# A change to a kernel

A Trainium2 kernel in raw Bass for eight cores. Each change is traced through the code before it is run; then its result is given, and at the end why.

## The inputs

From the reference program:

~~~python
kernel_name = 'mk_macaron_d2_jaxref_r8_62f761'
~~~

The reference program's inputs, by name, type and shape, before any split over the cores:

~~~text
L0_attn_x: float32 [4, 512, 128]
L0_attn_qkv_w: float32 [3072, 128]
L0_attn_out_w: float32 [128, 1024]
L0_attn_bias_p: float32 [16, 1, 1]
L0_attn_bias_a: float32 [16, 1, 1]
L0_attn_rope_freqs: float32 [32]
L0_ffn_gate_w: float32 [32, 128]
L0_ffn_gate_b: float32 [32]
L0_ffn_w1: float32 [32, 129, 512]
L0_ffn_w2: float32 [32, 513, 128]
L1_attn_Wq: float32 [128, 128]
L1_attn_Wk: float32 [128, 128]
L1_attn_Wv: float32 [128, 128]
L1_attn_Wo: float32 [128, 128]
L1_ffn_w_gate: float32 [352, 128]
L1_ffn_w_up: float32 [352, 128]
L1_ffn_w_down: float32 [128, 352]
~~~

## The kernel

This version passes the check below. Parts that the changes do not touch are left out, as marked.

~~~python
import math
from contextlib import ExitStack
import numpy as np
import concourse.bass as bass
from concourse import mybir
F32 = mybir.dt.float32
I32 = mybir.dt.int32
F32R = mybir.dt.float32r
ALU = mybir.AluOpType
ACT = mybir.ActivationFunctionType
AX = mybir.AxisListType
NCORES = 8
P = 128
B, S, D = 4, 512, 128
TB = S // P
TO = TB // 2
SO = TO * P
OWN = ((0, 3), (1, 2))
KEYS = (2 * P, 4 * P)
E, H1 = 32, 512
NJ = 4
NR = E // NJ
NC1 = H1 // P
LN_EPS = 1e-5
I4, BLK = 352, 16
I4P = 384
GR = 88
BIG = 3.0e38
WIN = S + 3 * P
NU = 8
SLOPES = [2.0 ** (-0.5 * (h + 1)) for h in range(16)]
def at(e, sem, value):
    if value <= 0:
        return
    e.wait_ge(sem, value)
class Chain:
    def __init__(self, e, sem):
        self.e, self.sem, self.n = e, sem, 0
    def __call__(self, ins):
        ins.then_inc(self.sem, 1)
        self.n += 1
        self.e.wait_ge(self.sem, self.n)
def build(nc, a, out):
    ctx = ExitStack()
    with ctx:
        def sb(name, shape, dt=F32):
            return ctx.enter_context(nc.sbuf_tensor(name, shape, dt))
        def sem(name):
            return ctx.enter_context(nc.semaphore(name))
# ... lines 50 to 71 left out
        CT = gat[:, 2, :].rearrange("p (t m) -> p t m", t=TB)
        scr = sb("scr", [P, 6, 512])
        SS = sb("SS", [P, 2, S])
        qcos = sb("qcos", [P, S])
        RB = sb("RB", [P, TB, P])
        cosT = sb("cosT", [P, S])
        sinT = sb("sinT", [P, S])
        dist = sb("dist", [P, WIN])
        Dm = sb("Dm", [P, KEYS[0] + KEYS[1]])
        parity = sb("parity", [P, 2])
# ... lines 82 to 95 left out
        PS = ctx.enter_context(nc.psum_tensor("PS", [P, 8, 512], F32))
        phase1, phase2 = ExitStack(), ExitStack()
        def own(stack, name, shape, dt=F32):
            return stack.enter_context(nc.sbuf_tensor(name, shape, dt))
# ... lines 100 to 114 left out
        PT0_odd = own(phase2, "PT0_odd", [P, 2, 4, S])
        QS0, KH0, KL0 = (QS0_even, QS0_odd), (KH0_even, KH0_odd), (KL0_even, KL0_odd)
        EARLY_V = 4
        def V0(n):
            v = W1[:, 16 * WIN + n * S:16 * WIN + (n + 1) * S] if n < EARLY_V else gat[:, 0, :]
            return v.rearrange("p (k m) -> p k m", k=4)
        LOW = (low_bits[:, 0, :], low_bits[:, 1, :])
        COSP = (qcos[:, :], kcs[:, 0, :])
        SINP = (gat[:, 3, :], kcs[:, 1, :])
        HIGH = (scr[:, 5, :], gat[:, 1, :])
        OT = gat[:, 2, :]
        PP = scr[:, 0:4, :]
        RS = scr[:, 4, :]
# ... lines 128 to 176 left out
        def end_stage(e):
            e.drain().then_inc(s_bar, 1)
        def wait_stage(e, k):
            at(e, s_bar, 5 * k)
        def barrier(e, k):
            end_stage(e)
            wait_stage(e, k)
        XN_BEFORE = (0, 4, 8, 12, 16, 20)
        def ln_dve(e, ch, l, src, tiles):
            ln_stats(e, ch, l, src, tiles)
            ln_apply(e, src, range(tiles))
        def ln_stats(e, ch, l, src, tiles):
            for t in range(tiles):
                last = e.bn_stats(st[:, t, :], src[:, t, :])
            last.then_inc(s_st, 1)
            e.wait_ge(s_st, l + 1)
            for t in range(tiles):
                last = e.bn_aggr(mv[:, t, :], st[:, t, :])
            last.then_inc(s_ln, 1)
            e.wait_ge(s_std, l + 1)
            ch(e.reciprocal(rstd[:, 0:tiles], std[:, 0:tiles]))
        def ln_apply(e, src, tiles):
            for t in tiles:
                e.tensor_scalar(xn[:, t, :], src[:, t, :], mv[:, t, 0:1], rstd[:, t:t + 1], ALU.subtract, ALU.mult).then_inc(s_xn, 1)
        def ln_table(e, l):
            e.activation(warm[:, l:l + 1], eps[:, 0:1], ACT.Sqrt)
        def ln_act(e, l, tiles):
            e.wait_ge(s_ln, l + 1)
            e.activation(std[:, 0:tiles], mv[:, 0:tiles, 1], ACT.Sqrt, bias=eps[:, 0:1]).then_inc(s_std, 1)
            e.activation(warm[:, 6 + l:7 + l], eps[:, 0:1], ACT.Silu if l in (3, 5) else ACT.Exp)
            wait_stage(e, l)
        def keep_warm(e, bank, count):
            for _ in range(count):
                e.matmul(PS[:, bank, 0:P], ident[:, :], ident[:, :], start=True, stop=True)
        def xt_pe(e, l, k):
            for t in range(TB):
                e.wait_ge(s_xn, XN_BEFORE[l] + t + 1)
                last = e.transpose(PS[:, 0, t * P:(t + 1) * P], xn[:, t, :], ident[:, :])
            last.then_inc(s_tp, 1)
        def xt_act(e, k):
            e.wait_ge(s_tp, k + 1)
            e.activation(xT[:, :], PS[:, 0, :], ACT.Copy).then_inc(s_xT, 1)
        WARM_LN, WARM_COPY, WARM_TOP8, WARM_QUANT, WARM_H, WARM_STEP = 8, 4, 14, (22, 14), (28, 10), 3
        def moe_pe(e, r, k):
            if r == 1:
                keep_warm(e, 2, WARM_LN)
            xt_pe(e, 2 * r, k)
            if r == 0:
                e.wait_ge(s_gw, 1)
            else:
                keep_warm(e, 2, WARM_COPY)
            e.wait_ge(s_xT, k + 1)
            e.matmul(PS[:, 4, :], gwTp[:, :], xT[:, :], start=True, stop=True).then_inc(s_lg, 1)
            if r == 0:
                e.wait_ge(s_ldb, 16)
                e.wait_ge(s_sl1, 1)
            e.matmul(PS[:, 1, :], sel1[:, :], b1p, start=True, stop=False, skip_group_check=True)
            e.matmul(PS[:, 3, 0:D], sel1[:, :], b2p, start=True, stop=False, skip_group_check=True)
            if r == 1:
                keep_warm(e, 2, WARM_TOP8)
            e.wait_ge(s_C, r + 1)
            for t in range(TB):
                last = e.transpose(PS[:, 5, t * P:(t + 1) * P], prob[:, t * P:(t + 1) * P], ident[:, :])
            last.then_inc(s_ctp, 1)
            keep_warm(e, 2, WARM_COPY)
            e.wait_ge(s_CT, r + 1)
            for t in range(TB):
                last = e.matmul(PS[:, 6, 0:P], xn[:, t, :], CT[:, t, :], start=(t == 0), stop=(t == TB - 1))
            last.then_inc(s_mps, 1)
            e.wait_ge(s_mT, r + 1)
            for g in range(NR):
                e.wait_ge(s_w1[g], 16 * (r + 1))
                for j in range(NJ):
                    last = e.matmul(PS[32 * j:32 * j + NR, 1, :], mTm[:, j, NR * g:NR * g + NR], w1_sb[:, NJ * g + j, :],
                                    start=False, stop=(g == NR - 1), skip_group_check=True)
            last.then_inc(s_h, 1)
            e.wait_ge(s_hg, r + 1)
            for c in range(NC1):
                last = e.transpose(PS[:, 2, c * P:(c + 1) * P], hsb[:, c::NC1], ident[:, :])
            last.then_inc(s_htp, 1)
            e.wait_ge(s_hT, r + 1)
            for g in range(NR):
                if r == 0 and g >= NR // 2:
                    keep_warm(e, 7, WARM_COPY)
                e.wait_ge(s_w2[g], 16 * (r + 1))
                for c in range(NC1):
                    for j in range(NJ):
                        last = e.matmul(PS[32 * j:32 * j + NR, 3, 0:D], hTm[:, c, j, NR * g:NR * g + NR],
                                        w2_sb[:, NJ * g + j, c, :], start=False, stop=(g == NR - 1 and c == NC1 - 1),
                                        skip_group_check=True)
            last.then_inc(s_ops, 1)
            e.wait_ge(s_o, r + 1)
            for t in range(TB):
                last = e.matmul(PS[:, 7, t * P:(t + 1) * P], prob[:, t * P:(t + 1) * P], o_sb[:, :], start=True, stop=True,
                                skip_group_check=True)
            last.then_inc(s_y0, 1)
            if r == 1:
                prep_pe(e)
        def moe_act(e, r, k):
# ... lines 276 to 279 left out
            e.wait_ge(s_ctp, r + 1)
            e.activation(gat[:, 2, :], PS[:, 5, :], ACT.Copy).then_inc(s_CT, 1)
            if r == 0:
                prep_act(e)
            e.wait_ge(s_h, r + 1)
            e.activation(hsb, PS[:, 1, :], ACT.Gelu).then_inc(s_hg, 1)
            if r == 0:
                e.wait_ge(s_pc, 1)
                e.wait_ge(s_abs, 1)
                for h in range(16):
                    e.activation(T0[:, h, :], dist[:, :], ACT.Ln, bias=1.0, scale=acol[:, h:h + 1]).then_inc(s_log, 1)
            e.wait_ge(s_ops, r + 1)
            e.activation(o_sb[:, :], PS[:, 3, 0:D], ACT.Copy).then_inc(s_o, 1)
            ln_table(e, 2 * r + 1)
            if r == 1:
                prep_copies(e)
        s_pc, s_abs = sem("attn0_bias_scales_ready"), sem("distances_ready")
        def table(e, h):
            e.wait_ge(s_log, h + 1)
            e.tensor_scalar(T0[:, h, :], T0[:, h, :], pcol[:, h:h + 1], None, ALU.mult).then_inc(s_tab, 1)
        def moe_dve(e, ch, r):
            ln_dve(e, ch, 2 * r, x, TB)
# ... lines 302 to 313 left out
            ch(e.max(top[:, :], prob))
            e.tensor_scalar(col[:, 0:1], top[:, 0:1], -1.0, None, ALU.mult).then_inc(s_nm, 1)
            e.match_replace(rest, top[:, :], prob, BIG)
            e.wait_ge(s_ex, r + 1)
# ... lines 318 to 349 left out
        MAGIC = 1.5 * 2.0 ** 22
        def quant_scale(e, ch, src, sc, ri):
            ch(e.tensor_reduce(sc, src, AX.X, ALU.max, apply_absolute_value=True))
            ch(e.tensor_scalar(sc, sc, 1.0 / 6.0, 1e-12, ALU.mult, ALU.max))
            ch(e.reciprocal(ri, sc))
        def quant_magic(e, ch, src, ri, xs, ex, m):
            ch(e.scalar_tensor_tensor(xs, src, 1.0 - 2.0 ** -22, ri, ALU.mult, ALU.mult))
            ch(e.tensor_scalar(ex, xs.bitcast(I32), 0x7F800000, None, ALU.bitwise_and))
            return e.tensor_scalar(m, ex.bitcast(F32), 1.0, MAGIC, ALU.max, ALU.mult)
        def bc(sc, nb):
            return sc.unsqueeze(2).broadcast_to([sc.shape[0], nb, BLK])
        def blocks(v):
            return v.rearrange("p (n k) -> p n k", k=BLK)
        def weight_operands(rows, nb):
            n = nb * BLK
            return q8_sc[0:rows, 0:nb], q8_ri[0:rows, 0:nb], q8_xs[0:rows, 0:n], q8_e[0:rows, 0:n], q8_m[0:rows, 0:n]
        def weight_scale(e, ch, w, rows, nb):
            sc, ri, xs, ex, m = weight_operands(rows, nb)
            quant_scale(e, ch, blocks(w), sc, ri)
            ch(quant_magic(e, ch, blocks(w), bc(ri, nb), blocks(xs), blocks(ex.bitcast(I32)), blocks(m)))
        def weight_round(e, ch, w, rows, nb):
            sc, ri, xs, ex, m = weight_operands(rows, nb)
            ch(e.tensor_tensor(xs, xs, m, ALU.add))
            ch(e.tensor_tensor(xs, xs, m, ALU.subtract))
            e.tensor_tensor(blocks(w), blocks(xs), bc(sc, nb), ALU.mult).then_inc(s_wq, 1)
        def gate_up(half):
            return wraw[0:GR, 4 * half:4 * half + 4, :].rearrange("p j d -> p (j d)"), GR, 4 * D // BLK
        def down_weight():
            return wdraw, P, I4 // BLK
# ... lines 379 to 384 left out
        UT = (TB // 2, TO // 2)
        def q_operands(r, kind, p):
            nt = UT[r]
            if kind == "x":
                src = dst = blocks(xn[:, nt * p:nt * p + nt, :].rearrange("p t d -> p (t d)"))
                n = nt * D
            else:
                src = blocks(f_h[:, p, 0:nt, :].rearrange("p t i -> p (t i)"))
                dst = f_hq[:, p, 0:nt, 0:I4].rearrange("p t (n k) -> p t n k", k=BLK)
                n = nt * I4
            return src, dst, [v[:, p, 0:n] for v in (q_xs, q_e, q_m)], [v[:, p, 0:n // BLK] for v in (q_sc, q_ri)]
        def quant_round(e, ch, r, kind, p):
# ... lines 397 to 400 left out
            if kind == "x":
                return e.tensor_tensor(dst, blocks(xs), bc(sc, nb), ALU.mult).then_inc(s_qx, 1)
            nt = UT[r]
            xb = blocks(xs).rearrange("p (t n) k -> p t n k", t=nt)
# ... lines 405 to 408 left out
        def banks(r, p, first):
            return slice(first, first + 2) if UT[r] == 2 else slice(first + p, first + p + 1)
        def h_tile(r, p, k):
            return TB * r + UT[r] * p + k
        def h_parts(r, p, k):
            return r + 1 if p == 0 else UT[0] * r + k + 1
# ... lines 415 to 455 left out
        def fp4_act(e, r, l):
            nt = UT[r]
            ln_act(e, l, 2 * nt)
            for p in range(2):
                n = 2 * r + p
                e.wait_ge(s_fxt, n + 1)
                e.activation(xT[:, nt * p * P:nt * (p + 1) * P], PS[:, 0, 0:nt * P], ACT.Copy).then_inc(s_fxT, 1)
                e.wait_ge(s_ga, n + 1)
                e.activation(f_sg[:, p, 0:nt, :], PS[:, banks(r, p, 2), 0:I4], ACT.Silu).then_inc(s_sg, 1)
# ... lines 465 to 471 left out
        def fp4_dve(e, ch, r, l, src_x):
            nt = UT[r]
            def scale(kind, p):
                src, dst, (xs, ex, mm), (sc, ri) = q_operands(r, kind, p)
                quant_scale(e, ch, src, sc, ri)
                return quant_magic(e, ch, src, bc(ri, sc.shape[-1]), blocks(xs), blocks(ex.bitcast(I32)), blocks(mm))
# ... lines 478 to 486 left out
            for p in range(2):
# ... lines 488 to 492 left out
                if p == 0:
                    scale("h", p).then_inc(s_q1, 1)
                else:
                    ch(scale("h", p))
# ... lines 497 to 505 left out
        def fp4_pool(e, ch, r):
            e.wait_ge(s_q1, r + 1)
            quant_round(e, ch, r, "h", 0)
        BOTH = ("scores_in_psum", "scores_ready", "exp_ready", "recip_ready", "recip_spread", "probsT_in_psum",
                "probsT_ready", "rsum_in_psum", "rsum_ready", "v_ready", "out_in_psum", "outT_ready", "y_in_psum")
        ONLY = (("q_in_psum", "k_in_psum", "v_in_psum", "q_rotated", "k_rotated", "q_ready", "k_ready", "q_high", "k_high",
                 "q_low", "k_low", "q_stacked", "k_stacked", "first_q0_masked", "first_q1_masked"),
                ("q_in_psum", "k_in_psum", "v_in_psum", "all_v_ready", "q_high", "k_high", "q_low", "k_low", "q_masked",
                 "probsT_ready_dve"))
        QK = ("q", "k")
        STACKED = (4 * 16, 8 * 16)
        names = {(w, n): sem(f"a{w}_{n}") for w in (0, 1) for n in BOTH + ONLY[w]}
        def g_(w, n):
            return names[(w, n)]
        HB = (2, 4)
        NB = (8, 4)
        QT = (TB, TO)
        def width(w, u):
            return S if w == 0 else KEYS[u % TO]
        def v_bank(n):
            return (2, 3, 6, 7)[n] if n < EARLY_V else 4
        PV_AT, RSUMS_AT, RSUMS_COPY_AT, OUT_AT, Y_AT = (3, 3, 6, 6), 5, 6, 0, 2
        T_LAG, EVAC_LAG = 1, 2
        PT = ((PT0_even, PT0_odd), (PT1[:, 0], PT1[:, 1]))
        LAST = tuple((((0, n // 2, 6), (n // 2, n, 4))) for n in (S, SO))
        RBW = (RB, RB1)
        DVE_EVAC = ((), (1, 5))
        def qk1_bank(n, k):
            if k == 0:
                half = (0, 0, SO, SO)[n]
                return PS[:, (5, 6, 6, 5)[n], half:half + SO]
            return PS[:, (4, 2, 4, 7)[n], :]
        def score_bank(w, U):
            return U % 2 if w == 0 or U < NU else (0, 1, 4)[U % 3]
        def wait_evac(e, w, U):
            if U < 0:
                return
            n, u = divmod(U, NU)
            late = DVE_EVAC[w]
            if u in late:
                e.wait_ge(g_(w, "probsT_ready_dve"), n * len(late) + late.index(u) + 1)
            else:
                e.wait_ge(g_(w, "probsT_ready"), n * (NU - len(late)) + sum(v not in late for v in range(u + 1)))
        def evac(e, w, n, u):
            e.wait_ge(g_(w, "probsT_in_psum"), n * NU + u + 1)
            at(e, g_(w, "out_in_psum"), n - 1)
            h, qt = u // QT[w], u % QT[w]
            nk = width(w, u) // P
            dst = PT[w][n % 2][:, h, 0:nk, qt * P:(qt + 1) * P]
            src = PS[:, 2 + u % 2, 0:nk * P].rearrange("p (k m) -> p k m", k=nk)
            if u in DVE_EVAC[w]:
                e.tensor_copy(dst, src).then_inc(g_(w, "probsT_ready_dve"), 1)
            else:
                e.activation(dst, src, ACT.Copy).then_inc(g_(w, "probsT_ready"), 1)
        def wait_stacked(e, k, n):
            at(e, g_(0, QK[k] + "_stacked"), n * STACKED[k])
        K_FIRST = PT0_odd[:, 0, 0, :]
        def q_first(h):
            return PT0_odd[:, 0, 1 + h, :]
        def att_pe(e, w):
            def scores(n, u):
                U = n * NU + u
                bank = score_bank(w, U)
                if w == 1 and U == NU:
                    e.wait_ge(g_(1, "k_low"), 3)
                else:
                    at(e, g_(w, "scores_ready"), U - 1 if w == 0 or U < NU else U - 2)
                h, qt = u // QT[w], u % QT[w]
                q0 = qt * P
                if w == 0 and n == 0:
                    if u == 0:
                        e.wait_ge(g_(0, "k_ready"), 1)
                    if qt == 0:
                        e.wait_ge(g_(0, ("first_q0_masked", "first_q1_masked")[h]), 1)
                    last = e.matmul(PS[:, bank, :], q_first(h)[:, q0:q0 + P], K_FIRST, start=True, stop=True)
                elif w == 0:
                    if u == 0:
                        for k in range(2):
                            wait_stacked(e, k, n)
                    lhs = QS0[n % 2][:, h, q0:q0 + P]
                    e.matmul(PS[:, bank, :], lhs, KH0[n % 2][:, h, :], start=True, stop=False)
                    last = e.matmul(PS[:, bank, :], lhs, KL0[n % 2][:, h, :], start=False, stop=True)
                else:
                    if n == 0 or u == 0:
                        e.wait_ge(g_(1, "q_masked"), h + 1 if n == 0 else 4 + n)
                    wd_ = width(1, u)
                    last = e.matmul(PS[:, bank, 0:wd_], QP1[:, n, h, q0:q0 + P], K4[:, n, 0:wd_], start=True, stop=True)
                last.then_inc(g_(w, "scores_in_psum"), 1)
            def proj(n, k):
                if k == 0:
                    at(e, g_(0, "v_ready"), n - 2)
                else:
                    at(e, g_(0, "rsum_ready"), n - 3)
                at(e, g_(0, QK[k] + "_rotated"), n)
                e.matmul(PS[:, 4 + k, :], wqkv[:, n, k, :], xT[:, :], start=True, stop=True).then_inc(g_(0, QK[k] + "_in_psum"), 1)
            def v_proj(n):
                if n >= EARLY_V:
                    e.wait_ge(g_(0, "q_rotated"), min(n + 3, NB[0]))
                for t in range(TB):
                    last = e.matmul(PS[:, v_bank(n), t * P:(t + 1) * P], xT[:, t * P:(t + 1) * P], wqkv[:, n, 2, :], start=True, stop=True,
                                    skip_group_check=True)
                last.then_inc(g_(0, "v_in_psum"), 1)
            def proj1(n, k):
                if (n, k) in ((2, 1), (3, 0)):
                    e.wait_ge(g_(1, QK[k] + "_low"), 1)
                rhs = (xTo, xT)[k]
                e.matmul(qk1_bank(n, k), wqk1[:, k, n, :], rhs[:, :], start=True, stop=True)\
                    .then_inc(g_(1, QK[k] + "_in_psum"), 1)
            def probs_t(n, u):
                U = n * NU + u
                wait_evac(e, w, U - 2)
                if w == 1 and n == 0:
                    keep_warm(e, 2 + u % 2, WARM_STEP)
                e.wait_ge(g_(w, "exp_ready"), U + 1)
                for k in range(width(w, u) // P):
                    last = e.transpose(PS[:, 2 + u % 2, k * P:(k + 1) * P], PP[:, u % 4, k * P:(k + 1) * P], ident[:, :])
                last.then_inc(g_(w, "probsT_in_psum"), 1)
            def pv(n, k):
                if k == 0:
                    wait_evac(e, w, (n + 1) * NU - 1)
                    if DVE_EVAC[w]:
                        wait_evac(e, w, n * NU + DVE_EVAC[w][-1])
                    e.wait_ge(g_(w, "v_ready"), n + 1)
                    at(e, g_(w, "outT_ready"), n)
                    if (w, n) == (1, 0):
                        e.wait_ge(g_(1, "q_low"), 3)
                M = P // HB[w]
                q0, q1 = (0, S) if w == 0 else (0 if k * P < KEYS[0] else P, SO)
                for h in range(HB[w]):
# ... lines 635 to 639 left out
            def rsums(n):
                e.wait_ge(g_(w, "recip_spread"), n + 1)
                at(e, g_(w, "rsum_ready"), n)
                if w == 0:
                    e.wait_ge(g_(0, "k_rotated"), min(n + 4, NB[0]))
                else:
                    e.wait_ge(g_(1, "q_low"), 4)
                for t in range(QT[w]):
                    last = e.transpose(PS[:, 5, t * P:(t + 1) * P], RBW[w][:, t, :], ident[:, :])
                last.then_inc(g_(w, "rsum_in_psum"), 1)
            def y(n):
                e.wait_ge(g_(w, "outT_ready"), n + 1)
                if (w, n) == (1, 0):
                    e.wait_ge(g_(1, "k_low"), 4)
                y_tiles(n, range(QT[w]))
            def y_tiles(n, tiles):
                rhs = wo1[:, n, :] if w == 1 else wo0[:, n, :]
                for t in tiles:
                    last = e.matmul(PS[:, 7, t * P:(t + 1) * P], OT[:, t * P:(t + 1) * P], rhs,
                                    start=(n == 0 and t == 0), stop=(n == NB[w] - 1), skip_group_check=True)
                last.then_inc(g_(w, "y_in_psum"), 1)
            N = NB[w]
            if w == 0:
                keep_warm(e, 7, 10)
                xt_pe(e, 1, 1)
                keep_warm(e, 7, WARM_COPY)
                e.wait_ge(s_ldq, 16)
                e.wait_ge(s_xT, 2)
                proj(0, 1)
                proj(0, 0)
                v_proj(0)
                v_proj(1)
                proj(1, 1)
                v_proj(2)
                v_proj(3)
                proj(1, 0)
            else:
                keep_warm(e, 7, WARM_LN)
                xt_pe(e, 4, 3)
                keep_warm(e, 7, WARM_COPY)
                e.wait_ge(s_ld1, 16 * 6)
# ... lines 681 to 690 left out
                last.then_inc(g_(1, "v_in_psum"), 1)
                proj1(3, 1)
            scores(0, 0)
            scores(0, 1)
            done = 2
            if w == 0:
                e.wait_ge(g_(0, "v_ready"), EARLY_V)
                e.wait_ge(s_ldo, 16)
            else:
                proj1(2, 1)
                proj1(3, 0)
                e.wait_ge(g_(1, "k_low"), 2)
                e.wait_ge(g_(1, "all_v_ready"), 1)
            for n in range(N):
                for u in range(NU):
                    ahead = n * NU + u + (3 if w == 1 and n * NU + u >= NU - 2 else 2)
                    while done <= min(ahead, N * NU - 1):
                        scores(done // NU, done % NU)
                        done += 1
                    if w == 0:
                        if u in (0, 2) and n + 2 < N:
                            proj(n + 2, 1 if u == 0 else 0)
                        if u == 7 and n >= EARLY_V:
                            v_proj(n)
                    for k in range(4):
                        if n >= 1 and u == PV_AT[k]:
                            pv(n - 1, k)
                    if n >= 1 and u == RSUMS_AT:
                        rsums(n - 1)
# ... lines 720 to 728 left out
            for i, (q0, q1, bank) in enumerate(LAST[w]):
                for u in (max(v for v in range(NU) if v % QT[w] < q1 // P), *DVE_EVAC[w]):
                    wait_evac(e, w, (N - 1) * NU + u)
                e.wait_ge(g_(w, "v_ready"), N)
                e.wait_ge(g_(w, "outT_ready"), N - 1)
                M = P // HB[w]
# ... lines 735 to 746 left out
        SCALED = (2, 3)
        def scaled_buffer(w):
            return lambda U: (SS, SS1)[w][:, U % SCALED[w], :]
        def att_act(e, w):
            N = NB[w]
            scaled = scaled_buffer(w)
            def exps(n, u):
                U = n * NU + u
                e.wait_ge(g_(w, "scores_ready"), U + 1)
                at(e, g_(w, "probsT_in_psum"), U - 3)
                wd_ = width(w, u)
                e.activation(PP[:, u % 4, 0:wd_], scaled(U)[:, 0:wd_], ACT.Exp, bias=nmax[:, u % 4:u % 4 + 1],
                             scale=-1.0, accum_out=sums[:, u % 4:u % 4 + 1]).then_inc(g_(w, "exp_ready"), 1)
            def rsums(n):
                e.wait_ge(g_(w, "rsum_in_psum"), n + 1)
                at(e, g_(w, "outT_ready"), n)
                e.activation(RS[:, 0:QT[w] * P], PS[:, 5, 0:QT[w] * P], ACT.Copy).then_inc(g_(w, "rsum_ready"), 1)
            def v_copy(n):
                if n > EARLY_V:
                    e.wait_ge(g_(0, "out_in_psum"), n)
                e.wait_ge(g_(0, "v_in_psum"), n + 1)
                e.activation(V0(n).rearrange("p k m -> p (k m)"), PS[:, v_bank(n), :], ACT.Copy).then_inc(g_(0, "v_ready"), 1)
            def high(n, k):
                e.wait_ge(g_(0, QK[k] + "_ready"), n + 1)
                wait_stacked(e, k, n - 1)
                if k == 1:
                    at(e, g_(0, "scores_in_psum"), (n - 1) * NU)
                e.activation(HIGH[k].bitcast(F32R), COSP[k], ACT.Copy).then_inc(g_(0, QK[k] + "_high"), 1)
            def high1(n, k):
                e.wait_ge(g_(1, QK[k] + "_in_psum"), (1, 3, 3, 4)[n] if k == 0 else (1, 2, 4, 4)[n])
                if k == 0:
                    if n == 2:
                        e.wait_ge(g_(1, "q_low"), 2)
                    e.activation(Q4[:, n, :].bitcast(F32R), qk1_bank(n, 0), ACT.Copy, scale=qscale[:, n:n + 1])\
                        .then_inc(g_(1, "q_high"), 1)
                else:
                    e.activation(K4[:, n, :], qk1_bank(n, 1), ACT.Copy).then_inc(g_(1, "k_high"), 1)
            if w == 0:
                xt_act(e, 1)
                v_copy(0)
                v_copy(1)
                e.wait_ge(g_(0, "q_ready"), 1)
                e.activation(q_first(1), COSP[0], ACT.Copy, scale=parity[:, 1:2]).then_inc(g_(0, "first_q1_masked"), 1)
                v_copy(2)
                v_copy(3)
                high(1, 1)
            else:
                xt_act(e, 3)
                for n, k in ((0, 1), (0, 0), (1, 1)):
                    high1(n, k)
                e.wait_ge(g_(1, "v_in_psum"), 1)
                e.activation(V1[:, :, :].rearrange("p t m -> p (t m)"), PS[:, 3, :], ACT.Copy).then_inc(g_(1, "all_v_ready"), 1)
                high1(1, 0)
            for n in range(N):
                for u in range(NU):
# ... lines 802 to 806 left out
                        high1(2 + u // 4, (u - 1) % 3)
                    if u == RSUMS_COPY_AT and n >= 1:
                        rsums(n - 1)
                    if w == 0:
                        if u == 0 and n > EARLY_V:
                            v_copy(n - 1)
                        for m, k in {0: {2: ((1, 0),), 5: ((2, 1),)}, 1: {0: ((2, 0),), 5: ((3, 1),), 7: ((3, 0),)}}\
                                .get(n, {5: ((n + 2, 1),), 7: ((n + 2, 0),)}).get(u, ()):
                            if m < N:
                                high(m, k)
            for u in range(NU - EVAC_LAG, NU):
                evac(e, w, N - 1, u)
                if w == 0 and u == NU - 2:
                    v_copy(N - 1)
            rsums(N - 1)
        def add(e, n, k):
            e.wait_ge(g_(0, QK[k] + "_rotated"), n + 1)
            e.tensor_tensor(K_FIRST if (n, k) == (0, 1) else COSP[k], COSP[k], SINP[k], ALU.add).then_inc(g_(0, QK[k] + "_ready"), 1)
        def low(e, n, k):
            e.wait_ge(g_(0, QK[k] + "_high"), n)
            wait_stacked(e, k, n - 1)
            e.tensor_tensor(LOW[k], COSP[k], HIGH[k], ALU.subtract).then_inc(g_(0, QK[k] + "_low"), 1)
        def att_dve(e, ch, w):
            N = NB[w]
            ns = SCALED[w]
            scaled = scaled_buffer(w)
            def recip(n, u):
                e.reciprocal(rsum[:, n % 2, u:u + 1], sums[:, u % 4:u % 4 + 1]).then_inc(g_(w, "recip_ready"), 1)
            def step(n, u):
                U = n * NU + u
                e.wait_ge(g_(w, "scores_in_psum"), U + 1)
                if U >= ns:
                    e.wait_ge(g_(w, "exp_ready"), U - ns + 1)
                    recip((U - ns) // NU, (U - ns) % NU)
                wd_ = width(w, u)
                if w == 0:
                    h, qt = u // TB, u % TB
                    u0 = 3 * P - P * qt
                    e.wait_ge(s_tab, 2 * n + h + 1)
                    bias, scale = T0[:, 2 * n + h, u0:u0 + wd_], -0.125
                else:
                    h, o = u // TO, u % TO
                    c0 = KEYS[0] * o
                    bias, scale = Dm[:, c0:c0 + wd_], -SLOPES[4 * n + h]
                e.tensor_tensor_reduce(scaled(U)[:, 0:wd_], PS[:, score_bank(w, U), 0:wd_], bias, scale=scale, scalar=BIG, op0=ALU.add,
                                       op1=ALU.min, accum_out=nmax[:, u % 4:u % 4 + 1]).then_inc(g_(w, "scores_ready"), 1)
            def out_t(n):
                e.wait_ge(g_(w, "out_in_psum"), n + 1)
                e.wait_ge(g_(w, "rsum_ready"), n + 1)
                at(e, g_(w, "y_in_psum"), n)
                wd_ = QT[w] * P
                e.tensor_tensor(OT[:, 0:wd_], PS[:, 6, 0:wd_], RS[:, 0:wd_], ALU.mult).then_inc(g_(w, "outT_ready"), 1)
            def rope(n, k, part):
                if part == 0:
                    e.wait_ge(g_(0, QK[k] + "_in_psum"), n + 1)
                    if (n, k) == (1, 0):
                        e.wait_ge(g_(0, "first_q1_masked"), 1)
                    at(e, g_(0, QK[k] + "_low"), n - 1)
                    e.tensor_tensor(COSP[k], PS[:, 4 + k, :], cosT[:, :], ALU.mult)
                elif part == 1:
                    e.tensor_tensor(SINP[k][0:64, :], PS[64:128, 4 + k, :], sinT[64:128, :], ALU.mult)
                else:
                    e.tensor_tensor(SINP[k][64:128, :], PS[0:64, 4 + k, :], sinT[0:64, :], ALU.mult)\
                        .then_inc(g_(0, QK[k] + "_rotated"), 1)
            def low1(n, k):
                e.wait_ge(g_(1, QK[k] + "_high"), n + 1)
                if k == 1:
                    e.tensor_tensor(K4[64:128, n, :], qk1_bank(n, 1)[64:128, :], K4[64:128, n, :].bitcast(F32), ALU.subtract)\
                        .then_inc(g_(1, "k_low"), 1)
                else:
                    for r0 in (32, 96):
                        last = e.scalar_tensor_tensor(Q4[r0:r0 + 32, n, :], qk1_bank(n, 0)[r0:r0 + 32, :], qscale[r0:r0 + 32, n:n + 1],
                                                      Q4[r0:r0 + 32, n, :], ALU.mult, ALU.subtract)
                    last.then_inc(g_(1, "q_low"), 1)
            def mask_first():
                e.wait_ge(g_(1, "q_low"), 1)
                for h in range(4):
                    e.tensor_scalar(QP1[:, 0, h, :], Q4[:, 0, :], hmask4[:, h:h + 1], None, ALU.mult).then_inc(g_(1, "q_masked"), 1)
            if w == 0:
                ln_dve(e, ch, 1, x, TB)
                wait_stage(e, 1)
                for k in (1, 0):
                    for part in range(3):
                        rope(0, k, part)
                    add(e, 0, k)
                e.wait_ge(g_(0, "q_ready"), 1)
                e.tensor_scalar(q_first(0), COSP[0], parity[:, 0:1], None, ALU.mult).then_inc(g_(0, "first_q0_masked"), 1)
                for part in range(3):
                    rope(1, 1, part)
                add(e, 1, 1)
            else:
                ln_dve(e, ch, 4, x, TB)
                wait_stage(e, 4)
                e.wait_ge(s_xT, 4)
                xt3, xo3 = xT[:, :].rearrange("p (t m) -> p t m", t=TB), xTo[:, :].rearrange("p (t m) -> p t m", t=TO)
                ch(e.tensor_scalar(xo3, xt3[:, 1:3, :], mine[:, 1:2], None, ALU.mult))
                e.scalar_tensor_tensor(xo3, xt3[:, 0::3, :], mine[:, 0:1], xo3, ALU.mult, ALU.add).then_inc(s_xTo, 1)
                low1(0, 1)
                low1(0, 0)
                mask_first()
            for n in range(N):
                for u in range(NU):
                    step(n, u)
                    if w == 0:
                        if n == 0 and u < 2:
                            for part in ((0,), (1, 2))[u]:
                                rope(1, 0, part)
                        k_at = 3 if n == 0 else 2
                        for k, part in {k_at: ((1, 0), (1, 1), (1, 2)), 4: ((0, 0), (0, 1)), 5: ((0, 2),)}.get(u, ()):
                            if n + 2 < N:
                                rope(n + 2, k, part)
                    if w == 1:
                        split = {0: (1, 1), 1: (1, 0), 2: (2, 0), 3: (2, 1), 5: (3, 0), 6: (3, 1)}
# ... lines 920 to 929 left out
            for u in range(NU - ns, NU):
                e.wait_ge(g_(w, "exp_ready"), (N - 1) * NU + u + 1)
                recip(N - 1, u)
            out_t(N - 2)
# ... lines 934 to 945 left out
        def att_pool(e, ch, w):
            N = NB[w]
            def spread(n):
                e.wait_ge(g_(w, "recip_ready"), (n + 1) * NU)
                at(e, g_(w, "rsum_in_psum"), n)
                shape = [P, QT[w], HB[w], P // HB[w]]
                e.tensor_tensor(RBW[w][:, :, :].rearrange("p t (h m) -> p t h m", h=HB[w]),
                                rsum[:, n % 2, 0:NU].rearrange("p (h t) -> p t h", t=QT[w]).unsqueeze(3).broadcast_to(shape),
                                one[:, 0:1].unsqueeze(2).unsqueeze(3).broadcast_to(shape), ALU.mult).then_inc(g_(w, "recip_spread"), 1)
            def masks(n):
                e.wait_ge(g_(1, "q_low"), n + 1)
                shape = [P, 4, SO]
                e.tensor_tensor(QP1[:, n, :, :], Q4[:, n, :].unsqueeze(1).broadcast_to(shape),
                                hmask4[:, :].unsqueeze(2).broadcast_to(shape), ALU.mult).then_inc(g_(1, "q_masked"), 1)
            if w == 0:
                low(e, 1, 1)
                add(e, 1, 0)
                low(e, 1, 0)
            else:
                ch(e.memset(VS1[:, :, :, :, :], 0.0))
                e.wait_ge(g_(1, "all_v_ready"), 1)
                for n in range(N):
                    e.tensor_copy(VS1[:, n, :, :, 0:8],
                                  V1[:, :, 32 * n:32 * n + 32].rearrange("p k (j d) -> p k j d", j=4)).then_inc(g_(1, "v_ready"), 1)
                    if n == 0:
                        masks(1)
# ... lines 972 to 981 left out
            spread(N - 1)
        def stacks(e, n, k, part):
            src = (HIGH[k], LOW[k])[part]
            e.wait_ge(g_(0, QK[k] + ("_high", "_low")[part]), n)
            for h in range(2):
                if k == 0:
                    p0 = 64 * part
                    e.dma_start(QS0[n % 2][p0:p0 + 64, h, :].bitcast(F32), src[h::2, :]).then_inc(g_(0, "q_stacked"), 16)
                else:
                    dst = (KH0, KL0)[part][n % 2]
                    for c in (0, 64):
                        e.dma_start(dst[c:c + 64, h, :].bitcast(F32), src[h::2, :]).then_inc(g_(0, "k_stacked"), 16)
        def att0_sp(e):
            done = 0
            for n in range(1, NB[0]):
# ... lines 997 to 1000 left out
                while done < NR - 2 and (done + 1) * NJ * H1 <= heads * WIN:
                    e.wait_ge(g_(0, "scores_ready"), heads * TB)
                    w1_load(e, done)
                    done += 1
            e.wait_ge(g_(0, "out_in_psum"), EARLY_V)
            w1_load(e, NR - 1)
            for g in range(done, NR - 3):
                e.wait_ge(g_(0, "scores_ready"), -(-(g + 1) * NJ * H1 // WIN) * TB)
                w1_load(e, g)
            e.wait_ge(g_(0, "q_ready"), NB[0])
            e.dma_start(wdraw, a["wdn"]).then_inc(s_ldd, 16)
            for k in range(2):
# ... lines 1013 to 1032 left out
        def fp4_load(e, half):
            e.dma_start(wraw[0:GR, 4 * half:4 * half + 4, :], a["wgu"][half].rearrange("(j p) d -> p j d", p=GR)).then_inc(s_ldg[half], 16)
        def w1_load(e, g):
            n = NJ * H1
            e.dma_start(W1[:, n * g:n * (g + 1)], a["w1"][g]).then_inc(s_w1[g], 16)
        def w2_load(e, g):
            n = NJ * NC1 * D
            e.dma_start(W2[:, n * g:n * (g + 1)], a["w2"][g]).then_inc(s_w2[g], 16)
        def consts_pool(e, ch):
# ... lines 1042 to 1048 left out
            e.tensor_copy(sel1[:, :].rearrange("p (j b) -> p j b", j=NJ)[:, :, 0:NR],
                          ident[0:E, 0:E].rearrange("p (r j) -> p j r", j=NJ)).then_inc(s_sl1, 1)
            e.iota(cosT[:, :], [[1, S]], base=0, channel_multiplier=0, allow_small_or_imprecise_dtypes=True).then_inc(s_io, 1)
            ch(e.iota(dist[:, :], [[1, WIN]], base=-3 * P, channel_multiplier=-1, allow_small_or_imprecise_dtypes=True))
            for c in range(2):
# ... lines 1054 to 1061 left out
        TWO_PI = 2.0 * math.pi
# ... lines 1063 to 1065 left out
        RND = 1.5 * 2.0 ** 23
# ... lines 1067 to 1089 left out
            def window(start, w):
                cut = WIN // 2
                if start < cut < start + w:
                    return [(0, cut - start, d1[:, 0, start:cut]), (cut - start, w, d1[:, 1, 0:start + w - cut])]
                c = start // cut
                return [(0, w, d1[:, c, start - c * cut:start - c * cut + w])]
# ... lines 1096 to 1105 left out
        def prep_copies(e):
            for i, (bank, dst) in enumerate(((6, wd[:, :, :].rearrange("p c m -> p (c m)")), (2, wgu[:, I4:]), (1, wgu[:, 0:I4]))):
                e.wait_ge(s_wtp, i + 1)
                e.activation(dst, PS[:, bank, 0:dst.shape[-1]], ACT.Copy).then_inc(s_wcp, 1)
        def prep_act(e):
            e.wait_ge(s_d1, 2)
            e.activation(dist[:, :], dist[:, :], ACT.Abs).then_inc(s_abs, 1)
            e.wait_ge(s_trig, 1)
            e.activation(cosT[:, :], scr[:, 0, :], ACT.Sin).then_inc(s_trg, 1)
            e.activation(sinT[:, :], scr[:, 2, :], ACT.Sin).then_inc(s_trg, 1)
        def prep_pe(e):
            e.wait_ge(s_wq, 1)
            for c in range(3):
                last = e.transpose(PS[:, 6, c * P:(c + 1) * P], wdraw_p[:, c * P:(c + 1) * P], ident[:, :])
            last.then_inc(s_wtp, 1)
            for half, bank in ((1, 2), (0, 1)):
                e.wait_ge(s_wq, 3 - half)
                for j in range(4):
                    last = e.transpose(PS[:, bank, j * GR:(j + 1) * GR], wraw[0:GR, 4 * half + j, :], ident[0:GR, 0:GR])
                last.then_inc(s_wtp, 1)
# ... lines 1126 to 1217 left out
def kernel(**inputs):
# ... lines 1219 to 1227 left out
    wqk1 = _np.stack([_np.tile(t[w].reshape(D, 4, 1, 32), (1, 1, 4, 1)).reshape(D, 4, P) for w in ("L1_attn_Wq", "L1_attn_Wk")])
# ... lines 1229 to 1241 left out
    cst = _np.concatenate([
        t["L0_ffn_gate_w"].T, _np.zeros((P, 2), _np.float32),
        _np.tile(t["L0_attn_bias_a"].reshape(1, 16), (P, 1)), _np.tile(t["L0_attn_bias_p"].reshape(1, 16), (P, 1)),
        qscale, _np.tile(_np.repeat(t["L0_attn_rope_freqs"], 2), 2).reshape(P, 1), gate_b.reshape(P, 1)], axis=1)
# ... lines 1246 to 1252 left out
    aps = {k[3:]: nc.dram_tensor(k, v.shape, _mybir.dt.from_np(v.dtype), kind="ExternalInput").ap() for k, v in maps[0].items()}
    out = nc.dram_tensor("out", (TO, P, D), F32, kind="ExternalOutput").ap()
# ... lines 1255 to 1262 left out
~~~

## The check

Each version is built for the chip and then run in the instruction-level simulator with its race detector on. The run must end, and the outputs must be finite and agree with the reference within bounds. A version can fail by a data race, a semaphore race, a deadlock, NaN or inf, wrong values, a read of memory that it has not written, or a refusal by the build. The simulator fills memory that was never written with NaN and refuses most reads of bytes that still belong to an earlier tile.

## Change 1, to the kernel above

~~~diff
--- before.py
+++ after.py
@@ -216,7 +216,7 @@
         def xt_act(e, k):
             e.wait_ge(s_tp, k + 1)
             e.activation(xT[:, :], PS[:, 0, :], ACT.Copy).then_inc(s_xT, 1)
-        WARM_LN, WARM_COPY, WARM_TOP8, WARM_QUANT, WARM_H, WARM_STEP = 8, 4, 14, (22, 14), (28, 10), 3
+        WARM_LN, WARM_COPY, WARM_TOP8, WARM_QUANT, WARM_H = 8, 4, 14, (22, 14), (18, 10)
         def moe_pe(e, r, k):
             if r == 1:
                 keep_warm(e, 2, WARM_LN)
@@ -509,7 +509,8 @@
         BOTH = ("scores_in_psum", "scores_ready", "exp_ready", "recip_ready", "recip_spread", "probsT_in_psum",
                 "probsT_ready", "rsum_in_psum", "rsum_ready", "v_ready", "out_in_psum", "outT_ready", "y_in_psum")
         ONLY = (("q_in_psum", "k_in_psum", "v_in_psum", "q_rotated", "k_rotated", "q_ready", "k_ready", "q_high", "k_high",
-                 "q_low", "k_low", "q_stacked", "k_stacked", "first_q0_masked", "first_q1_masked"),
+                 "q_low", "k_low", "q_stacked", "k_stacked", "first_q0_masked", "first_q1_masked", "q_cos", "k_cos",
+                 "q_swapped", "k_swapped"),
                 ("q_in_psum", "k_in_psum", "v_in_psum", "all_v_ready", "q_high", "k_high", "q_low", "k_low", "q_masked",
                  "probsT_ready_dve"))
         QK = ("q", "k")
@@ -562,6 +563,10 @@
         K_FIRST = PT0_odd[:, 0, 0, :]
         def q_first(h):
             return PT0_odd[:, 0, 1 + h, :]
+        def cos_part(n, k):
+            return PT0_odd[:, 1, 2 - 2 * k, :] if n == 0 else COSP[k]
+        def sin_part(n, k):
+            return PT0_odd[:, 1, 3 - 2 * k, :] if n == 0 else SINP[k]
         def att_pe(e, w):
             def scores(n, u):
                 U = n * NU + u
@@ -596,7 +601,11 @@
                     at(e, g_(0, "v_ready"), n - 2)
                 else:
                     at(e, g_(0, "rsum_ready"), n - 3)
-                at(e, g_(0, QK[k] + "_rotated"), n)
+                if (n, k) == (1, 1):
+                    e.wait_ge(g_(0, "k_cos"), 1)
+                    e.wait_ge(g_(0, "k_swapped"), 1)
+                else:
+                    at(e, g_(0, QK[k] + "_rotated"), n)
                 e.matmul(PS[:, 4 + k, :], wqkv[:, n, k, :], xT[:, :], start=True, stop=True).then_inc(g_(0, QK[k] + "_in_psum"), 1)
             def v_proj(n):
                 if n >= EARLY_V:
@@ -613,10 +622,8 @@
                     .then_inc(g_(1, QK[k] + "_in_psum"), 1)
             def probs_t(n, u):
                 U = n * NU + u
+                e.wait_ge(g_(w, "exp_ready"), U + 1)
                 wait_evac(e, w, U - 2)
-                if w == 1 and n == 0:
-                    keep_warm(e, 2 + u % 2, WARM_STEP)
-                e.wait_ge(g_(w, "exp_ready"), U + 1)
                 for k in range(width(w, u) // P):
                     last = e.transpose(PS[:, 2 + u % 2, k * P:(k + 1) * P], PP[:, u % 4, k * P:(k + 1) * P], ident[:, :])
                 last.then_inc(g_(w, "probsT_in_psum"), 1)
@@ -625,7 +632,7 @@
                     wait_evac(e, w, (n + 1) * NU - 1)
                     if DVE_EVAC[w]:
                         wait_evac(e, w, n * NU + DVE_EVAC[w][-1])
-                    e.wait_ge(g_(w, "v_ready"), n + 1)
+                    e.wait_ge(g_(w, "v_ready"), max(n + 1, EARLY_V) if w == 0 else n + 1)
                     at(e, g_(w, "outT_ready"), n)
                     if (w, n) == (1, 0):
                         e.wait_ge(g_(1, "q_low"), 3)
@@ -668,10 +675,8 @@
                 proj(0, 1)
                 proj(0, 0)
                 v_proj(0)
+                proj(1, 1)
                 v_proj(1)
-                proj(1, 1)
-                v_proj(2)
-                v_proj(3)
                 proj(1, 0)
             else:
                 keep_warm(e, 7, WARM_LN)
@@ -694,7 +699,7 @@
             scores(0, 1)
             done = 2
             if w == 0:
-                e.wait_ge(g_(0, "v_ready"), EARLY_V)
+                e.wait_ge(g_(0, "v_ready"), 2)
                 e.wait_ge(s_ldo, 16)
             else:
                 proj1(2, 1)
@@ -710,6 +715,8 @@
                     if w == 0:
                         if u in (0, 2) and n + 2 < N:
                             proj(n + 2, 1 if u == 0 else 0)
+                        if n == 0 and u in (1, 3):
+                            v_proj(2 + u // 2)
                         if u == 7 and n >= EARLY_V:
                             v_proj(n)
                     for k in range(4):
@@ -766,6 +773,13 @@
                     e.wait_ge(g_(0, "out_in_psum"), n)
                 e.wait_ge(g_(0, "v_in_psum"), n + 1)
                 e.activation(V0(n).rearrange("p k m -> p (k m)"), PS[:, v_bank(n), :], ACT.Copy).then_inc(g_(0, "v_ready"), 1)
+            def swap(n, k):
+                if (n, k) == (0, 1):
+                    e.wait_ge(g_(0, "k_cos"), 1)
+                else:
+                    e.wait_ge(g_(0, QK[k] + "_in_psum"), n + 1)
+                e.activation(sin_part(n, k)[0:64, :], PS[64:128, 4 + k, :], ACT.Copy)
+                e.activation(sin_part(n, k)[64:128, :], PS[0:64, 4 + k, :], ACT.Copy).then_inc(g_(0, QK[k] + "_swapped"), 1)
             def high(n, k):
                 e.wait_ge(g_(0, QK[k] + "_ready"), n + 1)
                 wait_stacked(e, k, n - 1)
@@ -783,13 +797,13 @@
                     e.activation(K4[:, n, :], qk1_bank(n, 1), ACT.Copy).then_inc(g_(1, "k_high"), 1)
             if w == 0:
                 xt_act(e, 1)
+                swap(0, 1)
                 v_copy(0)
+                swap(1, 1)
+                e.wait_ge(g_(0, "q_ready"), 1)
+                e.activation(q_first(1), cos_part(0, 0), ACT.Copy, scale=parity[:, 1:2]).then_inc(g_(0, "first_q1_masked"), 1)
                 v_copy(1)
-                e.wait_ge(g_(0, "q_ready"), 1)
-                e.activation(q_first(1), COSP[0], ACT.Copy, scale=parity[:, 1:2]).then_inc(g_(0, "first_q1_masked"), 1)
-                v_copy(2)
-                v_copy(3)
-                high(1, 1)
+                swap(1, 0)
             else:
                 xt_act(e, 3)
                 for n, k in ((0, 1), (0, 0), (1, 1)):
@@ -810,7 +824,9 @@
                     if w == 0:
                         if u == 0 and n > EARLY_V:
                             v_copy(n - 1)
-                        for m, k in {0: {2: ((1, 0),), 5: ((2, 1),)}, 1: {0: ((2, 0),), 5: ((3, 1),), 7: ((3, 0),)}}\
+                        if n == 0 and u in (2, 4):
+                            v_copy(1 + u // 2)
+                        for m, k in {0: {0: ((1, 1),), 2: ((1, 0),), 5: ((2, 1),)}, 1: {0: ((2, 0),), 5: ((3, 1),), 7: ((3, 0),)}}\
                                 .get(n, {5: ((n + 2, 1),), 7: ((n + 2, 0),)}).get(u, ()):
                             if m < N:
                                 high(m, k)
@@ -819,9 +835,15 @@
                 if w == 0 and u == NU - 2:
                     v_copy(N - 1)
             rsums(N - 1)
+        SWAPPED = ((0, 1), (1, 1), (1, 0))
         def add(e, n, k):
             e.wait_ge(g_(0, QK[k] + "_rotated"), n + 1)
-            e.tensor_tensor(K_FIRST if (n, k) == (0, 1) else COSP[k], COSP[k], SINP[k], ALU.add).then_inc(g_(0, QK[k] + "_ready"), 1)
+            e.tensor_tensor(K_FIRST if (n, k) == (0, 1) else cos_part(n, k), cos_part(n, k), sin_part(n, k),
+                            ALU.subtract if (n, k) in SWAPPED else ALU.add).then_inc(g_(0, QK[k] + "_ready"), 1)
+        def sin_pool(e, n, k):
+            e.wait_ge(g_(0, QK[k] + "_swapped"), 1 if k == 0 else n + 1)
+            e.wait_ge(g_(0, QK[k] + "_cos"), 1 if k == 0 else n + 1)
+            e.tensor_tensor(sin_part(n, k), sin_part(n, k), sinT[:, :], ALU.mult).then_inc(g_(0, QK[k] + "_rotated"), 1)
         def low(e, n, k):
             e.wait_ge(g_(0, QK[k] + "_high"), n)
             wait_stacked(e, k, n - 1)
@@ -859,15 +881,18 @@
             def rope(n, k, part):
                 if part == 0:
                     e.wait_ge(g_(0, QK[k] + "_in_psum"), n + 1)
-                    if (n, k) == (1, 0):
-                        e.wait_ge(g_(0, "first_q1_masked"), 1)
                     at(e, g_(0, QK[k] + "_low"), n - 1)
-                    e.tensor_tensor(COSP[k], PS[:, 4 + k, :], cosT[:, :], ALU.mult)
+                    e.tensor_tensor(cos_part(n, k), PS[:, 4 + k, :], cosT[:, :], ALU.mult)
                 elif part == 1:
-                    e.tensor_tensor(SINP[k][0:64, :], PS[64:128, 4 + k, :], sinT[64:128, :], ALU.mult)
+                    e.tensor_tensor(sin_part(n, k)[0:64, :], PS[64:128, 4 + k, :], sinT[64:128, :], ALU.mult)
                 else:
-                    e.tensor_tensor(SINP[k][64:128, :], PS[0:64, 4 + k, :], sinT[0:64, :], ALU.mult)\
+                    e.tensor_tensor(sin_part(n, k)[64:128, :], PS[0:64, 4 + k, :], sinT[0:64, :], ALU.mult)\
                         .then_inc(g_(0, QK[k] + "_rotated"), 1)
+            def cos_only(n, k):
+                e.wait_ge(g_(0, QK[k] + "_in_psum"), n + 1)
+                if n == 1:
+                    e.wait_ge(g_(0, QK[k] + "_swapped"), 1 + k)
+                e.tensor_tensor(cos_part(n, k), PS[:, 4 + k, :], cosT[:, :], ALU.mult).then_inc(g_(0, QK[k] + "_cos"), 1)
             def low1(n, k):
                 e.wait_ge(g_(1, QK[k] + "_high"), n + 1)
                 if k == 1:
@@ -885,15 +910,13 @@
             if w == 0:
                 ln_dve(e, ch, 1, x, TB)
                 wait_stage(e, 1)
-                for k in (1, 0):
-                    for part in range(3):
-                        rope(0, k, part)
-                    add(e, 0, k)
+                cos_only(0, 1)
+                for part in range(3):
+                    rope(0, 0, part)
+                add(e, 0, 0)
                 e.wait_ge(g_(0, "q_ready"), 1)
-                e.tensor_scalar(q_first(0), COSP[0], parity[:, 0:1], None, ALU.mult).then_inc(g_(0, "first_q0_masked"), 1)
-                for part in range(3):
-                    rope(1, 1, part)
-                add(e, 1, 1)
+                e.tensor_scalar(q_first(0), cos_part(0, 0), parity[:, 0:1], None, ALU.mult).then_inc(g_(0, "first_q0_masked"), 1)
+                cos_only(1, 1)
             else:
                 ln_dve(e, ch, 4, x, TB)
                 wait_stage(e, 4)
@@ -908,9 +931,9 @@
                 for u in range(NU):
                     step(n, u)
                     if w == 0:
-                        if n == 0 and u < 2:
-                            for part in ((0,), (1, 2))[u]:
-                                rope(1, 0, part)
+                        if n == 0 and u == 0:
+                            add(e, 1, 1)
+                            cos_only(1, 0)
                         k_at = 3 if n == 0 else 2
                         for k, part in {k_at: ((1, 0), (1, 1), (1, 2)), 4: ((0, 0), (0, 1)), 5: ((0, 2),)}.get(u, ()):
                             if n + 2 < N:
@@ -958,8 +981,12 @@
                 e.tensor_tensor(QP1[:, n, :, :], Q4[:, n, :].unsqueeze(1).broadcast_to(shape),
                                 hmask4[:, :].unsqueeze(2).broadcast_to(shape), ALU.mult).then_inc(g_(1, "q_masked"), 1)
             if w == 0:
+                sin_pool(e, 0, 1)
+                add(e, 0, 1)
+                sin_pool(e, 1, 1)
+                sin_pool(e, 1, 0)
+                add(e, 1, 0)
                 low(e, 1, 1)
-                add(e, 1, 0)
                 low(e, 1, 0)
             else:
                 ch(e.memset(VS1[:, :, :, :, :], 0.0))
~~~

### Trace

1. The diff, in order.
 - Warm-up: `WARM_STEP` goes, the first `WARM_H` count drops from 28 to 18, and `probs_t` loses its `keep_warm` and swaps its two waits.
 - Names: four semaphores `q_cos`, `k_cos`, `q_swapped`, `k_swapped`, for w = 0.
 - `cos_part`, `sin_part`: for n = 0 they map to PT0_odd[:, 1, 0..3, :], otherwise COSP/SINP.
 - PE: `proj(1,1)` waits k_cos and k_swapped; `pv` waits `max(n + 1, EARLY_V)`; `v_proj(2)`, `v_proj(3)` (banks 6, 7) move to n = 0, u = 1 and 3; the pre-loop wait drops from 4 to 2.
 - ACT: `swap` for (0,1), (1,1), (1,0); `v_copy(2)`, `v_copy(3)` move to u = 2, 4; `high(1,1)` moves to u = 0.
 - Pool: `sin_pool`, `add(0,1)` and `add(1,0)` ahead of `low(1,1)`.
 - DVE: `cos_only`; `add(1,1)` and `cos_only(1,0)` come after step(0,0).

2. Are the new n = 0 buffers disjoint? For k = 1, cos is index 2 - 2 = 0 and sin is 3 - 2 = 1. For k = 0 they are 2 and 3. All have h = 1, while K_FIRST is [0,0] and q_first(h) is [0,1], [0,2]. No overlap. PT0_odd is `own(phase2, ...)` with default F32. Its first writer is `cos_only(0,1)`, after DVE's `wait_stage(e, 1)`; `swap(0,1)` waits k_cos 1, so ACT writes after the same stage. Evac writes PT0_odd at n = 1, behind scores that needed k_ready 1 and first_q0_masked, then ACT's own mask. All the readers have finished.

3. Is the rotation still the same arithmetic? Before: lower = lo·cos + hi·sinT[64:128], upper = hi·cos + lo·sinT[0:64]. A rotation in the passing code requires sinT[64:128] = -s and sinT[0:64] = +s; the frequencies are `_np.tile(_np.repeat(..., 2), 2)`, equal in both halves. Now `swap` puts hi in rows 0:64 and lo in rows 64:128, and `sin_pool` multiplies by sinT row for row, giving +hi·s and -lo·s. `ALU.subtract` for `SWAPPED` gives lo·cos - hi·s and hi·cos + lo·s. These match. (0,0) and every n ≥ 2 stay on `rope` with ADD, and `SWAPPED` omits them.

4. Bank 5, first two trips. `proj(0,1)` gives k_in_psum 1; `cos_only(0,1)` reads and gives k_cos 1; `swap(0,1)` waits k_cos 1, reads, and gives k_swapped 1 on its second copy. ScalarE is strict FIFO, so the first copy is done too. `proj(1,1)` waits both at 1 before overwriting. Then `swap(1,1)` waits k_in_psum 2, and `cos_only(1,1)` waits k_swapped 1 + 1 = 2. The Trainium skill's PSUM page says two engines on one bank × quadrant collide even when both read; here the two readers are serialized in each trip. `proj(2,1)` waits k_rotated 2, which `sin_pool(1,1)` raises only after k_swapped 2 and k_cos 2.

5. Bank 4. `rope(0,0)` is all DVE and raises q_rotated 1, which `proj(1,0)` waits for. `swap(1,0)` waits q_in_psum 2; `cos_only(1,0)` waits q_swapped 1 + 0 = 1. `proj(2,0)` waits q_rotated 2 from `sin_pool(1,0)`, which waits q_swapped 1 and q_cos 1. Covered.

6. Can mixed incrementers satisfy a wait wrongly? k_rotated 1, 2 come from Pool and 3 from DVE's rope(2,1), which needs k_in_psum 3, hence k_rotated 2. q_rotated 1 is DVE, 2 is Pool after `swap(1,0)` (after proj(1,0), so after 1), 3 follows proj(2,0). k_ready 1 is Pool's `add(0,1)`; 2 is DVE's `add(1,1)`, placed behind step(0,0), whose scores waited for k_ready 1. q_ready 1 is DVE's; 2 is Pool's, behind q_rotated 2. Each count has one source.

7. Pool hazards. The Trainium skill's GPSIMD page warns that consecutive Pool instructions are no barrier between cores. `add(0,1)` reads sin_part after waiting k_rotated 1, and `add(1,0)` waits q_rotated 2, each being the producer's semaphore. cos_part(0,1) and COSP[0] are covered by the k_cos and q_cos waits. All operands are SBUF, so Pool never touches PSUM. DVE's `add(1,1)` reads SINP[1] after k_rotated 2, and its own COSP[1] is covered through k_cos 2.

8. Later overwrites. rope(2,1) writes COSP[1] after k_low 1; low follows high, both reading it. SINP[1]'s last reader is DVE's `add(1,1)`, which raises k_ready 2; high waits for that, so k_low 1 covers this read too. The dropped `first_q1_masked` wait guarded qcos; the mask now reads cos_part(0,0), so qcos no longer needs it.

9. Deadlock before the loop.
 - PE: proj(0,1), proj(0,0), v_proj(0), proj(1,1), v_proj(1), proj(1,0), scores.
 - ACT: swap(0,1), v_copy(0), swap(1,1), q_ready 1, v_copy(1), swap(1,0).
 - DVE: cos_only(0,1), rope(0,0), add(0,0), mask, cos_only(1,1), step(0,0).
 - Pool runs as its inputs land.

 proj(1,1) needs only swap(0,1) and cos_only(0,1); step(0,0) needs Pool's add(0,1). No cycle appears.

10. Deadlock inside n = 0. ACT `high(1,1)` at u = 0 needs k_ready 2, from DVE after step(0,0), from Pool after sin_pool(1,1), all pre-loop inputs. `high(1,0)` at u = 2 needs Pool's add(1,0), which needs cos_only(1,0) at DVE u = 0. DVE rope(2,1) at u = 3 needs k_low 1, after k_high 1 at ACT u = 0. rope(2,0) at u = 4 needs q_low 1, after ACT u = 2. `v_copy(2)` at ACT u = 2 needs v_proj(2) at PE u = 1, where scores up to (0,3) need scores_ready 2 only. `v_copy(3)` at u = 4 needs PE u = 3, where scores (0,5) need scores_ready 4. The exact place of exps, evac and probs_t is in left-out lines of the two loops; nothing printed closes a loop.

11. V banks. PE waits v_ready 2 before the loop, so banks 2 and 3 are copied out before probs_t writes them. v_proj(2) and (3) use banks 6 and 7. pv(0) waits v_ready max(1, 4) = 4, so both copies are complete before pv writes bank 6, and y(0) on bank 7 follows outT_ready 1. V0(2), V0(3) are thereby written before use; their W1 columns meet `w1_load` again only after out_in_psum 4.

12. The rest. `probs_t` needs both waits in any order. The removed warm matmuls in banks 2/3 and the lower `WARM_H` carry no data or increments. `WARM_STEP`'s one printed use goes too; any other would be in a left-out line. ACT's copies between 64-row halves start at 0 and 64 in F32. DVE's new instructions have one PSUM input or equal-partition SBUF inputs, so no quadrant clash arises.

13. Weighing: no fault was found. The riskiest new access is ACT and DVE both reading PSUM bank 5 while PE refills it; `e.wait_ge(g_(0, QK[k] + "_swapped"), 1 + k)`, together with the k_cos/k_swapped waits in `proj`, closes it. The forecast is a pass, with the remaining doubt in the left-out loop lines.

Verdict before the run: it passes the check (chance of passing: 88 in 100).

### Result

The version passed the check. It also gave the right result on a Trainium2 chip.

## Why change 1 passed

A near version failed with a data race:

~~~text
PsumBankConflict: PSUM bank conflict (core 0): Activation READ(PS) and the earlier DVE READ(PS) both use PSUM bank 5, partitions 64-95, and nothing orders them: the earlier instruction is DVE instruction #82 and engine Activation is only synchronized with DVE instructions through #81.
Prior Instruction I-3269 : DVE TensorTensor wait:S[a0_k_in_psum]>=1 out=[dt.float32@PT0_odd_set+2048:[[4096, 128], [1, 512]]] in=[dt.float32@PS_set+2560:[[4096, 128], [1, 512]], dt.float32@cosT_set:[[512, 128], [1, 512]]] op=AluOpType.mult  update:S[a0_k_cos]++1
[cut]
~~~

From that version to this one:

~~~diff
--- before.py
+++ after.py
@@ -775,5 +775,8 @@
                 e.activation(V0(n).rearrange("p k m -> p (k m)"), PS[:, v_bank(n), :], ACT.Copy).then_inc(g_(0, "v_ready"), 1)
             def swap(n, k):
-                e.wait_ge(g_(0, QK[k] + "_in_psum"), n + 1)
+                if (n, k) == (0, 1):
+                    e.wait_ge(g_(0, "k_cos"), 1)
+                else:
+                    e.wait_ge(g_(0, QK[k] + "_in_psum"), n + 1)
                 e.activation(sin_part(n, k)[0:64, :], PS[64:128, 4 + k, :], ACT.Copy)
                 e.activation(sin_part(n, k)[64:128, :], PS[0:64, 4 + k, :], ACT.Copy).then_inc(g_(0, QK[k] + "_swapped"), 1)
@@ -888,4 +891,6 @@
             def cos_only(n, k):
                 e.wait_ge(g_(0, QK[k] + "_in_psum"), n + 1)
+                if n == 1:
+                    e.wait_ge(g_(0, QK[k] + "_swapped"), 1 + k)
                 e.tensor_tensor(cos_part(n, k), PS[:, 4 + k, :], cosT[:, :], ALU.mult).then_inc(g_(0, QK[k] + "_cos"), 1)
             def low1(n, k):
@@ -913,5 +918,4 @@
                 e.tensor_scalar(q_first(0), cos_part(0, 0), parity[:, 0:1], None, ALU.mult).then_inc(g_(0, "first_q0_masked"), 1)
                 cos_only(1, 1)
-                cos_only(1, 0)
             else:
                 ln_dve(e, ch, 4, x, TB)
@@ -930,4 +934,5 @@
                         if n == 0 and u == 0:
                             add(e, 1, 1)
+                            cos_only(1, 0)
                         k_at = 3 if n == 0 else 2
                         for k, part in {k_at: ((1, 0), (1, 1), (1, 2)), 4: ((0, 0), (0, 1)), 5: ((0, 2),)}.get(u, ()):
~~~

The weak place is the projection bank of the first two rotations. `cos_only` on VectorE and `swap` on ScalarE both read `PS[:, 4 + k, :]`, and in the near version both could start once the matmul's count arrived. Before the change this pair did not exist: `rope` did all the reads of the q and k projections on VectorE.

The deciding rule comes from the message and agrees with the Trainium skill's PSUM page: two engines in one bank and quadrant collide even when both only read.

In the near version `swap(0, 1)` waited on `k_in_psum` 1, the same count that instruction I-3269 waits for. I-3269 is `cos_only(0, 1)`: it writes PT0_odd at offset 2048, reads bank 5 and updates `a0_k_cos`. The Activation side is likely the first copy of `swap(0, 1)`, from `PS[64:128, 4 + k, :]`; its printed record is cut.

Now `e.wait_ge(g_(0, "k_cos"), 1)` puts that swap behind I-3269. In the second trip the order is reversed: `swap` waits on `in_psum` 2, and `cos_only` waits on `_swapped` at `1 + k`, which is 2 for k and 1 for q. Before the refill of bank 5, `proj(1, 1)` waits for both readers. The refills `proj(2, 1)` and `proj(2, 0)` wait for rotated count 2, which Pool raises only after both readers are done.

The trace in hindsight. The forecast was right. Step 4 decided it, ordering both bank 5 trips with the right counts; step 5 did the same for bank 4.

Step 13 is false where it says the `1 + k` line, "together with the k_cos/k_swapped waits in `proj`, closes it". That line runs only under `if n == 1:`, and the `proj` waits hold PE. The first trip, the near version's likely pair, is closed by `swap(0, 1)` waiting on `k_cos` 1, as step 4 states.

Step 3 inferred the signs of the two halves of `sinT`, which left-out lines set, from the rotation that the passing code must compute, and steps 10 and 12 leaned partly on left-out lines. The pass and the correct chip result settle those signs and the loop order for these inputs.

To carry over. When part of a PSUM consumer moves to a second engine, check that the two readers of each bank and quadrant are ordered with each other in every trip, as well as with the matmul that fills the bank and the one that refills it.
